# A change to a kernel

A Trainium2 kernel in Tile. Each change is traced through the code before it is run; then its result is given, and at the end why.

## The inputs

The reference program's inputs, by name, type and shape:

~~~text
x: float32 [16, 192, 64, 64]
L0_conv_m0: float32 [192, 3, 1]
L0_conv_m1: float32 [192, 3, 3]
L0_conv_m2: float32 [192, 3, 3]
L0_conv_m3: float32 [192, 1, 3]
L0_conv_b0: float32 [192, 3, 1]
L0_conv_b1: float32 [192, 3, 1]
L0_conv_b2: float32 [192, 3, 1]
L0_conv_b3: float32 [192, 1, 1]
L0_conv_f0: float32 [192, 3, 1]
L0_conv_f1: float32 [192, 3, 1]
L0_conv_f2: float32 [192, 3, 1]
L1_conv_W: float32 [192, 960]
L1_conv_b: float32 [192]
L2_conv_x_proj_weight: float32 [4, 38, 192]
L2_conv_dt_projs_weight: float32 [4, 192, 6]
L2_conv_dt_projs_bias: float32 [4, 192]
L2_conv_A_logs: float32 [768, 16]
L2_conv_Ds: float32 [768]
L3_conv_w3: float32 [192, 1, 3, 3]
L3_conv_w5: float32 [192, 1, 5, 5]
L3_conv_wh: float32 [192, 1, 1, 7]
L3_conv_wv: float32 [192, 1, 7, 1]
L3_conv_pw: float32 [192, 192]
L3_conv_gamma: float32 [192]
L3_conv_beta: float32 [192]
~~~

## The kernel

This version passes the check below. Parts that the changes do not touch are left out, as marked.

~~~python
from contextlib import ExitStack
import numpy as np
import concourse.bass as bass
import concourse.tile as tile
from concourse import mybir
from concourse.bass import ds
from concourse.masks import make_identity
from concourse._compat import with_exitstack
F32 = mybir.dt.float32
BF16 = mybir.dt.bfloat16
AF = mybir.ActivationFunctionType
ALU = mybir.AluOpType
AX = mybir.AxisListType
PSUM = bass.MemoryType.PSUM
DRAM = bass.MemoryType.DRAM
P = 128
C = 192
NT = 3
HW = 64
L = HW * HW
BLOCKS = [(0, 0), (1, 0), (0, 1), (1, 1), (2, 1), (1, 2), (2, 2)]
INTO = [[(n, ji) for n, (ji, jo) in enumerate(BLOCKS) if jo == j] for j in range(NT)]
NG = 6
GR = 96
K, N, R = 4, 16, 6
LC = 1024
# ... lines 27 to 37 stand in the diff
    def __getattr__(self, name):
        call = getattr(self._engine, name)
        def run(*args, **kw):
            return self._tc.keep_in_program_order(call(*args, **kw))
        return run
class _Engines:
    def __init__(self, tc, in_order):
        nc = tc.nc
        of = (lambda e: _InOrder(tc, e)) if in_order else (lambda e: e)
        self.pe, self.act, self.dve = of(nc.tensor), of(nc.scalar), of(nc.vector)
        self.gps, self.sp = of(nc.gpsimd), of(nc.sync)
# ... lines 49 to 67 left out
def conv_preact_kernel(ctx: ExitStack, tc: tile.TileContext, a: dict):
# ... lines 69 to 72 left out
    def row_tiles(ap):
        return ap.rearrange("(j p) l -> p j l", p=P)
    dram = ctx.enter_context(tc.tile_pool(name="dram", bufs=1, space=DRAM))
    x1_d = dram.tile([NT * P, L], F32, name="x1_d")
    S = HW + 6
    x3_d = dram.tile([npair, NT, P, S, S], F32, name="x3_d")
    z_d = dram.tile([npair, NT * P, L], F32, name="z_d")
# ... lines 80 to 83 left out
    const = ctx.enter_context(tc.tile_pool(name="const", bufs=1))
    ident = const.tile([P, P], F32, name="ident")
    make_identity(nc, ident)
    BP = 96
    pick = const.tile([BP, 2 * N], BF16, name="pick")
    pick_mix = const.tile([BP, N, 2, 64], BF16, name="pick_mix")
    for part in range(3):
        rows = slice(32 * part, 32 * part + 32)
        nc.vector.tensor_copy(pick[rows, :], ident[rows, rows])
    for half in range(2):
        nc.vector.tensor_copy(
            pick_mix[:, :, half, :],
            pick[:, N * half : N * half + N].unsqueeze(2).to_broadcast([BP, N, 64]),
        )
    def load(name, shape, pool=const):
        t = pool.tile(shape, F32, name="t_" + name, tag="t_" + name)
# ... lines 100 to 108 stand in the diff
    b1c = load("b1c", [P, NT])
    wc = const.tile([P, NT, 7, 7], F32, name="wc")
    one_c = const.tile([P, 1], F32, name="one_c")
# ... lines 112 to 118 stand in the diff
    bias1 = const.tile([GR, NG, 2], F32, name="bias1")
    bias2 = const.tile([GR, NG, 2], F32, name="bias2")
    bias3 = const.tile([P, NT, 2], F32, name="bias3")
# ... lines 122 to 129 stand in the diff
        rows = shape[0]
        e = pool.tile([P] + shape[1:], F32, name="sp_e", tag="sp_e")[:rows]
        w1 = pool.tile([P] + shape[1:], F32, name="sp_w", tag="sp_w")[:rows]
        ln = pool.tile([P] + shape[1:], F32, name="sp_l", tag="sp_l")[:rows]
        nc.scalar.activation(e, v, AF.Abs, bias=bias)
        nc.scalar.activation(o, v, AF.Relu, bias=bias)
        nc.scalar.activation(e, e, AF.Exp, scale=-1.0)
        nc.scalar.activation(ln, e, AF.Ln, bias=1.0)
        nc.vector.tensor_scalar(w1, e, 1.0, -1.0, ALU.add, ALU.add)
        nc.gpsimd.tensor_tensor(e, e, w1, ALU.subtract)
        nc.gpsimd.tensor_tensor(ln, ln, e, ALU.add)
        nc.gpsimd.tensor_tensor(o, o, ln, ALU.add)
    exp_and_ln()
    nc.scalar.activation(a_neg, a_neg, AF.Exp)
    nc.vector.tensor_scalar(a_neg, a_neg, -1.0, None, ALU.mult)
    with tc.tile_pool(name="prep", bufs=1) as prep, tc.tile_pool(
        name="prep_ps", bufs=2, space=PSUM
    ) as pps:
# ... lines 148 to 173 left out
        for i, (src, dst) in enumerate(((bias0, bias1), (bias1, bias2))):
# ... lines 175 to 197 left out
        for g in range(NG):
# ... lines 199 to 211 left out
            for o, n, m, b in ((0, GR, w2, 1), (GR, 32, w23, 1), (P + GR, 32, w3[:, g, :], 2)):
                nc.vector.tensor_scalar(wt[:, g, o : o + n], m, tf[:, b, g : g + 1], None, ALU.mult)
# ... lines 214 to 225 left out
        ):
            nc.vector.tensor_tensor(part, part, w, ALU.add)
        for j in range(NT):
            diag = prep.tile([P, PE_TAPS, P], F32, name="diag", tag="diag", bufs=2)
            for t, (ty, tx) in enumerate(TAPS[:PE_TAPS]):
                nc.gpsimd.tensor_scalar(
                    diag[:, t, :], ident, wc[:, j, ty, tx : tx + 1], None, ALU.mult
                )
            nc.sync.dma_start(out=diag_d[:, j, :, :], in_=diag)
    class Made:
        def __init__(self, n):
            def d(name, shape, dtype=F32):
# ... lines 238 to 250 stand in the diff
    inside = slice(3, 3 + HW)
    nc.gpsimd.memset(X, 0.0)
    def rows_of(at, n):
        return X[:, 3 + at // HW : 3 + (at + n) // HW, inside]
    def image(ap):
        return ap.rearrange("p (h w) -> p h w", w=HW)
    def columns(ap):
        return ap.rearrange("p (h w) -> p w h", w=HW)
    def normalise(eng, o, v, gm, rstd, j):
        eng.tensor_scalar(o, v, gm[:, j : j + 1], rstd[:, j : j + 1], ALU.subtract, ALU.mult)
    def on_scalar(E, o, v, less, rstd, j):
        E.act.activation(o, v, AF.Identity, bias=less[:, j : j + 1])
        E.act.activation(o, o, AF.Copy, scale=rstd[:, j : j + 1])
    class Banks:
        def __init__(self, pool, many):
            self._pool, self._turn, self._many = pool, 0, many
        def __call__(self, name, which=None):
# ... lines 268 to 274 stand in the diff
        d2 = stat.tile([P, NT], F32, name="d2", tag="d2")
        half = stat.tile([P, NT], F32, name="half", tag="half")
        aside = E.in_order
        small = E.gps if aside else E.dve
        small.memset(half, -0.5)
        for j in tiles:
            E.dve.bn_aggr(mv[:, j, :], st[:, j, :, :].rearrange("p c s -> p (c s)"))
        mean, d2, half, mv = mean[:, :m], d2[:, :m], half[:, :m], mv[:, :m, :]
        gm, rstd = gm[:, :m], rstd[:, :m]
        if aside:
            E.act.copy(mean, mv[:, :, 0])
        else:
            E.dve.tensor_copy(mean, mv[:, :, 0])
        def mean_of(src):
            s = ps("gn_sum")
            for jo in tiles:
                into = [x for x in INTO[jo] if x[1] in tiles]
                for n, (b, ji) in enumerate(into):
                    E.pe.matmul(
                        s[:, jo : jo + 1],
                        grp[:, b, :],
                        src[:, ji : ji + 1],
# ... lines 297 to 301 left out
        s = yield from mean_of(mean)
        if aside:
            E.act.activation(gm, s, AF.Copy, scale=1.0 / 6.0)
        else:
            E.dve.tensor_scalar(gm, s, 1.0 / 6.0, None, ALU.mult)
        small.tensor_tensor(d2, mean, gm, ALU.subtract)
        small.tensor_tensor(d2, d2, d2, ALU.mult)
        small.tensor_tensor(d2, d2, mv[:, :, 1], ALU.add)
        yield
        s = yield from mean_of(d2)
        if aside:
            E.act.activation(d2, s, AF.Copy, scale=1.0 / 6.0)
            E.gps.tensor_scalar(d2, d2, 1e-5, None, ALU.add)
# ... lines 315 to 323 stand in the diff
                got = {}
                def load(u):
                    if u < 4 * NT:
                        j, c = divmod(u, 4)
                        got[u] = pool.tile([P, 1024], F32, name="f0x")
                        E.sp.dma_start(
                            out=got[u], in_=row_tiles(x_in[i])[:, j, 1024 * c : 1024 * c + 1024]
# ... lines 331 to 333 left out
                for u in range(4 * NT):
                    yield
                    load(u + 2)
                    j, c = divmod(u, 4)
                    x = got.pop(u)
                    def stats(x=x, j=j, c=c):
                        for h in range(2):
                            E.dve.bn_stats(
                                sts[0][:, j, 2 * c + h, :], x[:, 512 * h : 512 * h + 512]
                            )
                    E.later(stats)
            yield
            yield from group_norm(E, sts[0], stat, ps, gms[0], rstds[0])
            yield
# ... lines 348 to 355 stand in the diff
    def layer0(i, E, ps, deep, st, gm, rstd):
        with tc.tile_pool(name="l0w", bufs=1) as w_, tc.tile_pool(name="l0x", bufs=3) as xk, tc.tile_pool(
            name="l0", bufs=2
        ) as wk, tc.tile_pool(name="l0t", bufs=1) as tk:
            less = w_.tile([P, NT], F32, name="less")
            E.act.activation(less, gm, AF.Copy, scale=-1.0)
            wm = w_.tile([P, NG, P + GR], F32, name="wms")
            wt = w_.tile([GR, NG, 2 * P], F32, name="wts")
            E.sp.dma_start(out=wm, in_=wm_d)
            E.sp.dma_start(out=wt, in_=wt_d)
            biases = (bias0, bias1, bias2)
            last = slice(GR, P)
            def stream(chunks, no):
                xs, xns, m0s, lus, tails = {}, {}, {}, {}, []
                def load(at):
                    if at < len(chunks):
                        ci = chunks[at]
                        j, c = divmod(ci, 8)
                        xs[ci] = xk.tile([P, 512], F32, name="l0_x", tag=f"l0_x{no}")
                        E.sp.dma_start(
                            out=xs[ci], in_=row_tiles(x_in[i])[:, j, 512 * c : 512 * c + 512]
                        )
                def norm(at):
                    if at < len(chunks):
                        ci = chunks[at]
                        xns[ci] = wk.tile([P, 512], F32, name="l0_xn", tag=f"l0_xn{no}")
                        on_scalar(E, xns[ci], xs[ci], less, rstd, ci // 8)
# ... lines 383 to 386 left out
                        m0s[u] = wk.tile([P, 2, 512], F32, name="m0", tag=f"m0{no}")
# ... lines 388 to 397 left out
                def add(o, w, v):
                    E.pe.matmul(o, w, v, start=False, stop=True, skip_group_check=True)
                def out(ci, q, p, s):
                    rows = slice(32 * q, 32 * q + 32)
                    E.act.activation(
# ... lines 403 to 405 left out
                        bias=bias3[rows, ci // 8, s : s + 1],
# ... lines 407 to 439 left out
                def first(u, s):
                    if u < len(units):
# ... lines 442 to 444 left out
                        tanh(v, v, 0, g, s, scale=sp0[:, g : g + 1])
                def close(before):
                    if before is not None:
                        ci, q, g, ba, t2 = before
                        for s in (1, 0):
                            add(ba[s], wt[:, g, P:], t2[:, s, :])
# ... lines 451 to 460 left out
                for s in range(2):
                    first(0, s)
                yield "l0"
                before = None
                for u, (ci, q) in enumerate(units):
# ... lines 466 to 468 left out
                    m0 = m0s.pop(u)
                    if q == 0:
                        lus[ci] = wk.tile([P, 2, 512], F32, name="lu", tag=f"lu{no}")
                    close(before)
                    x_rows(u + 1)
                    yield "l0"
# ... lines 475 to 481 stand in the diff
                    if q == 1:
                        norm(at + 1)
                    yield "l0"
                    for s in (1, 0):
                        advance()
                        E.pe.matmul(ba[s], wm[:, g, GR:], m0[:, s, :], start=True, stop=True)
                        add(ba[s], wt[:, g, :P], t1[:, s, :])
                        first(u + 1, s)
                        tanh(t2[:, s, :], ba[s][:GR], 2, g, s)
                        if q == 3 and s == 0:
                            load(at + 2)
                            xns.pop(ci)
                        yield "l0"
                    before = ci, q, g, ba, t2
# ... lines 496 to 500 left out
            streams = [stream(list(range(n, 8 * NT, 3)), n) for n in range(3)] if deep else [
                stream(list(range(8 * NT)), 0)
            ]
            while streams:
                kind = None
                for g in list(streams):
                    kind = next(g, streams)
                    if kind is streams:
                        streams.remove(g)
                if streams:
                    yield kind
# ... lines 512 to 518 stand in the diff
            xps, xrs, after = {}, {}, []
            def rows(c):
                return max(8 * c - 1, 0), min(8 * c + 9, HW)
            def load(c):
                if c < 8:
                    r0, r1 = rows(c)
                    xp = xps[c] = xk.tile([P, NT, 10, 66], F32, name="l1_xp")
                    E.gps.memset(xp[:, :, :, 0:1], 0.0)
                    E.gps.memset(xp[:, :, :, 65:66], 0.0)
                    if c == 0:
                        E.gps.memset(xp[:, :, 0, 1:65], 0.0)
                    if c == 7:
                        E.gps.memset(xp[:, :, 9, 1:65], 0.0)
                    for j in range(NT):
                        E.sp.dma_start(
# ... lines 534 to 546 stand in the diff
                    v = xps[c][:, j, r0 - 8 * c + 1 : r1 - 8 * c + 1, 1:65]
                    normalise(E.gps, v, v, gm, rstd, j)
            def done(c, jo, p):
                x = xrs.pop((c, jo))
                yield
                yield
                E.dve.scalar_tensor_tensor(x, p, b1c[:, jo : jo + 1], x, ALU.add, ALU.add)
                yield
                E.later(lambda: E.dve.bn_stats(st[:, jo, c, :], x))
                E.sp.dma_start(out=row_tiles(o.x2)[:, jo, 512 * c : 512 * c + 512], in_=x)
                yield
            def advance():
                for g in list(after):
# ... lines 560 to 566 stand in the diff
                yield
            for c in range(8):
                at = 0
                for jo in range(NT):
                    p = ps("l1_p")
                    n, last = 0, 5 * len(INTO[jo]) - 1
                    for b, ji in INTO[jo]:
                        for s, (dy, dx) in enumerate(((0, 0), (0, 1), (0, -1), (1, 0), (-1, 0))):
                            E.pe.matmul(
                                p,
                                w1[:, b, s, :],
                                xps[c][:, ji, 1 + dy : 9 + dy, 1 + dx : 65 + dx],
                                start=(n == 0),
                                stop=(n == last),
                            )
                            n += 1
# ... lines 583 to 590 stand in the diff
                            advance()
                    after.append(done(c, jo, p))
            while after:
                yield
                advance()
            yield
    def project(o, E, ps):
        with tc.tile_pool(name="pjw", bufs=1) as w_, tc.tile_pool(name="pjx", bufs=3) as xk:
            less = w_.tile([P, NT], F32, name="less")
            E.act.activation(less, o.gm, AF.Copy, scale=-1.0)
            proj = w_.tile([P, NT, 2 * P + K * RD], F32, name="projs")
            E.sp.dma_start(out=proj, in_=a["proj"])
            xns = {}
            def load(c):
                if c < 8:
                    xns[c] = xk.tile([P, NT, 512], F32, name="pj_x")
                    for j in range(NT):
                        E.sp.dma_start(
                            out=xns[c][:, j, :],
                            in_=row_tiles(o.x2)[:, j, 512 * c : 512 * c + 512],
                        )
            after = []
            def norm(c, j):
                if c < 8:
                    on_scalar(E, xns[c][:, j, :], xns[c][:, j, :], less, o.rstd, j)
            def done(to, c, m, p):
                yield
# ... lines 618 to 624 stand in the diff
                    if next(g, after) is after:
                        after.remove(g)
            load(0)
            load(1)
# ... lines 629 to 633 left out
            for c in range(8):
                for at, (to, d0, m) in enumerate(
                    ((o.b, 0, P), (o.c, P, P), (o.dt, 2 * P, K * RD))
                ):
                    p = ps("pj_p")[:m]
                    for j in range(NT):
                        E.pe.matmul(
                            p, proj[:, j, d0 : d0 + m], xns[c][:, j, :], start=(j == 0), stop=(j == NT - 1)
# ... lines 642 to 645 left out
                    after.append(done(to, c, m, p))
                xns.pop(c)
                load(c + 2)
            while after:
                yield
                advance()
            yield
    def split(o, E):
# ... lines 654 to 660 stand in the diff
                    bts[m] = two.tile([P, LC], F32, name="bt")
                    E.sp.dma_start(out=bts[m][64:128, :], in_=o.b[64:128, LC * m : LC * m + LC])
            def load_dt(m):
                if m < NC_:
                    dts[m] = one.tile([2 * RD, LC], F32, name="dtn")
                    E.sp.dma_start(
                        out=dts[m].rearrange("p (h w) -> p h w", w=LC // HW),
                        in_=image(o.dt[: 2 * RD, :])[:, :, 16 * m : 16 * m + 16],
                    )
            load(0)
            load_dt(0)
            for _ in range(5):
                yield
            for m in range(NC_):
# ... lines 675 to 685 stand in the diff
                E.sp.dma_start(out=o.dtp[:, cs], in_=dt)
                load_dt(m + 1)
                for part in range(3):
                    h = one.tile([P, LC], BF16, name="part", tag=f"part{part}")
                    E.act.copy(h, bt)
                    if part < 2:
                        E.gps.tensor_tensor(bt, bt, h, ALU.subtract)
                    yield
                    for at, k in enumerate(ORDER):
                        E.sp.dma_start(
                            out=o.bp[k, 32 * part : 32 * part + 32, cs],
                            in_=h[32 * at : 32 * at + 32, :],
                        )
                yield
    def load_bp(sp, o, k, at):
# ... lines 701 to 706 stand in the diff
        for h in range(2):
            sp.dma_start(
                out=dt[32 * h : 32 * h + RD, :],
# ... lines 710 to 720 stand in the diff
    def load_first(o):
        k = ORDER[0]
# ... lines 723 to 753 stand in the diff
                    for m in range(NC_):
# ... lines 755 to 761 stand in the diff
                return v[:, at // HW : (at + n) // HW, :]
            def next_bp(t):
                if t < T:
                    j, k, at, first = todo[t]
                    bps[t] = load_bp(E.sp, o, k, at)
            def next_dt(t):
# ... lines 768 to 773 stand in the diff
                    E.sp.dma_start(out=xns[j], in_=row_tiles(o.x2)[:, j, :])
            less = p3.tile([P, NT], F32, name="less")
            E.act.activation(less, o.gm, AF.Copy, scale=-1.0)
            def norm_xn(j, part):
# ... lines 778 to 792 stand in the diff
                    1: ((0, slice(0, 64)), (1, slice(64, P))),
# ... lines 794 to 808 stand in the diff
                made[t] = delta, du
            def decay(s):
                t, n = divmod(s, N)
                j, k, at, first = todo[t]
                dA = dAs[s] = da.tile([P, LC], F32, name="dA")
                E.table(TANH)
                E.act.activation(dA, made[t][0], AF.Exp, scale=a_neg[:, k, j, n : n + 1])
            def spread(s):
                t, n = divmod(s, N)
                j, k, at, first = todo[t]
                pbt = pbs[s] = pb.tile([P, LC], F32, name="pbt")
                w = [
                    pick[:, n : n + 1].to_broadcast([BP, P]),
                    pick_mix[:, n, :, :].rearrange("p a b -> p (a b)"),
                    pick[:, N + n : N + n + 1].to_broadcast([BP, P]),
                ][j]
                for c in range(LC // 512):
                    cs = slice(512 * c, 512 * c + 512)
                    E.pe.matmul(pbt[:, cs], w, bps[t][:, cs], start=True, stop=True)
            def product(s):
                E.dve.tensor_tensor(pbs[s], made[s // N][1], pbs[s], ALU.mult)
            def scan(s):
                t, n = divmod(s, N)
# ... lines 832 to 882 stand in the diff
                elif k == 3:
                    of = [(ident, lambda: Xt[:, at : at + 512])]
                elif k == 2:
# ... lines 886 to 892 stand in the diff
                    E.later(lambda h=h: E.dve.bn_stats(st3[:, j, h, :], rows_of(512 * h, 512)))
# ... lines 894 to 906 stand in the diff
            gstep = iter(())
            gm0, rstd0, less0 = (p3.tile([P, NT], F32, name=f"first{n}") for n in range(3))
            def first_norm():
                yield from group_norm(E, st3, p3, ps, gm0, rstd0, range(2))
                E.act.activation(less0[:, 0:1], gm0[:, 0:1], AF.Copy, scale=-1.0)
            gn0 = first_norm()
# ... lines 913 to 930 stand in the diff
                    decay(s + 3)
                if s + 2 < total:
# ... lines 933 to 957 stand in the diff
                    E.between()
            E.between()
            for _ in gn0:
                pass
            return less0, rstd0
    def layer3(i, st3, less0, rstd0, o_next):
        E = _Engines(tc, False)
        with tc.tile_pool(name="l3s", bufs=1) as stat, tc.tile_pool(name="l3z", bufs=2) as zk, tc.tile_pool(
            name="l3w", bufs=1
        ) as w_, tc.tile_pool(name="l3", bufs=2) as wk, tc.tile_pool(name="l3gap", bufs=1) as gap, tc.tile_pool(
            name="l3x", bufs=1
# ... lines 969 to 977 stand in the diff
            for r in range(0, HW, 16):
                v = xps[0][:, 3 + r : 19 + r, inside]
                on_scalar(E, v, v, less0, rstd0, 0)
            pw = load("pw", [P, len(BLOCKS), P], w_)
            loaded = load_first(o_next) if o_next is not None else None
            gm = stat.tile([P, NT], F32, name="gm")
            rstd = stat.tile([P, NT], F32, name="rstd")
            banks = lambda name: pz.tile([P, 512], F32, name=name, tag="ps")
            for _ in group_norm(E, st3, stat, banks, gm, rstd):
                pass
            for j in range(1, NT):
                v = xps[j][:, inside, inside]
                normalise(nc.vector, v, v, gm, rstd, j)
            zst = stat.tile([P, NT, 8, 6], F32, name="zst")
            def window(j, c, rows, tap):
                return xps[j][:, c + tap[0] : c + tap[0] + rows, tap[1] : tap[1] + HW]
# ... lines 994 to 996 left out
            begun = None
            for c in range(4):
                if c == 2 and o_next is not None:
                    begun = begin(o_next, loaded, lambda: pt.tile([P, 1024], F32, name="l3_p"))
                ys = []
                for j in range(NT):
                    g = wk.tile([P, 1024], F32, name="l3_g")
                    for tap in TAPS[PE_TAPS:own]:
                        first = tap is TAPS[PE_TAPS]
                        m = g if first else wk.tile([P, 1024], F32, name="l3_m", bufs=3)
                        nc.scalar.activation(
                            image(m), window(j, 16 * c, 16, tap), AF.Copy, scale=factor(j, tap)
# ... lines 1009 to 1011 left out
                    ps = pt.tile([P, 1024], F32, name="l3_p")
                    for h in range(2):
                        cs = slice(512 * h, 512 * h + 512)
# ... lines 1015 to 1022 left out
                    for half in range(2):
                        for r in range(2):
                            rows = slice(64 * r, 64 * r + 64)
                            h = (half + r) % 2
                            cs = slice(512 * h, 512 * h + 512)
# ... lines 1028 to 1041 left out
                for jo in range(NT):
                    z = zk.tile([P, 1024], F32, name="z")
                    for h in range(2):
                        ps = pz.tile([P, 512], F32, name="zp", tag="ps")
# ... lines 1046 to 1063 left out
    def pair(i, q, more, begun):
        with tc.tile_pool(name="st3", bufs=1) as p3:
            st3 = p3.tile([P, NT, 8, 6], F32, name="st3")
            nxt = None if more is None else (more, sets[1 - q])
            first = scans(i, sets[q], p3, st3, begun, nxt)
            return layer3(i, st3, *first, None if more is None else sets[1 - q])
    with tc.tile_pool(name="f_ps", bufs=1, space=PSUM) as ps:
        for _ in front(0, sets[0], _Engines(tc, False), Banks(ps, 8), True):
            pass
    with tc.tile_pool(name="b_ps", bufs=1, space=PSUM) as ps:
        begun = begin(sets[0], load_first(sets[0]), lambda: ps.tile([P, LC], F32, name="b_v"))
    for i in range(npair):
        begun = pair(i, i % 2, i + 1 if i + 1 < npair else None, begun)
    with tc.tile_pool(name="fin", bufs=1) as fin, tc.tile_pool(
        name="fin_ps", bufs=1, space=PSUM
    ) as fps:
        same = load("same", [P, NT, NT, P], fin)
# ... lines 1081 to 1089 left out
        scale = fin.tile([P, NT], F32, name="scale")
# ... lines 1091 to 1093 left out
        def over_images(src):
            nc.vector.tensor_reduce(acc, src.rearrange("p i j -> p j i"), AX.X, ALU.add)
            ps = fps.tile([P, NT], F32, name="over", tag="over")
# ... lines 1097 to 1106 left out
        ps = over_images(zs[:, :, :, 0])
# ... lines 1108 to 1113 left out
        ps = over_images(dev)
# ... lines 1115 to 1119 left out
        with tc.tile_pool(name="last", bufs=3) as lp:
# ... lines 1121 to 1145 left out
def _layout(v):
# ... lines 1147 to 1174 left out
    for b in range(2):
        of = slice(b * C, (b + 1) * C)
# ... lines 1177 to 1198 left out
    same = (row[:, None] == row[None, :]).astype(f).reshape(NT, P, NT, P)
# ... lines 1200 to 1218 left out
~~~

## The check

Each version is built for the chip and then run in the instruction-level simulator with its race detector on. The run must end, and the outputs must be finite and agree with the reference within bounds. A version can fail by a data race, a semaphore race, a deadlock, NaN or inf, wrong values, a read of memory that it has not written, or a refusal by the build. The simulator fills memory that was never written with NaN and refuses most reads of bytes that still belong to an earlier tile. Tile gives a tile its slot at its first write; tiles of one tag take their slots in the order in which the code first writes them, while other ready work may be reordered; a deadlock over slots is found when the kernel is built. The race detector takes semaphore waits and drains, with what follows from them, as order. Queue order serves between TensorE's matmuls and transposes, except in the row-tile case below; on another engine it does not order a compute instruction's write after an earlier compute instruction's read, whatever the distance. It also counts as data races, when nothing orders them, two engines on one PSUM bank and 32-partition quadrant, reads included; two matmuls from different row tiles of one tiling mode into one bank and quadrant; and two Pool instructions in which different Q7 cores both read or both write the same 16 partitions, the cores being counted from each operand's start partition. A wait on an engine's compute instruction covers its earlier compute instructions. Most reads of SBUF or PSUM bytes last written under another tensor's name are refused, padding included.

## Change 1, to the kernel above

~~~diff
--- before.py
+++ after.py
@@ -27,11 +27,11 @@
 NC_ = L // LC
 ORDER = (1, 3, 0, 2)
 RD = 2 * R
-LATE = 4
+SUM = 6
 TAPS = [(3, 0), (3, 6), (0, 3), (6, 3)] + [(y, x) for y in range(1, 6) for x in range(1, 6)]
 PE_TAPS = 8
 GP_TAPS = 8
-GAP = 25
+GAP = 17
 class _InOrder:
     def __init__(self, tc, engine):
         self._tc, self._engine = tc, engine
@@ -100,9 +100,6 @@
         nc.sync.dma_start(out=t, in_=a[name])
         return t
     grp = load("grp", [P, len(BLOCKS), P])
-    dtw = const.tile([32 + RD, K, NT, P], F32, name="t_dtw")
-    for r in (0, 32):
-        nc.sync.dma_start(out=dtw[r : r + RD], in_=a["dtw"])
     dtb = load("dtb", [P, K, NT])
     a_neg = load("alog", [P, K, NT, N])
     dsk = load("dsk", [P, K, NT])
@@ -112,7 +109,6 @@
     minus_c = const.tile([P, 1], F32, name="minus_c")
     nc.vector.memset(one_c, 1.0)
     nc.vector.memset(minus_c, -1.0)
-    skip = const.tile([P, NT, P], F32, name="skip")
     tf = const.tile([GR, 3, NG], F32, name="tf")
     sp0 = const.tile([GR, NG], F32, name="sp0")
     bias0 = const.tile([GR, NG, 2], F32, name="bias0")
@@ -122,8 +118,6 @@
     nc.vector.tensor_tensor(dsk[:, 0, :], dsk[:, 0, :], dsk[:, 1, :], ALU.add)
     nc.vector.tensor_tensor(dsk[:, 2, :], dsk[:, 2, :], dsk[:, 3, :], ALU.add)
     nc.vector.tensor_tensor(dsk[:, 0, :], dsk[:, 0, :], dsk[:, 2, :], ALU.add)
-    for j in range(NT):
-        nc.vector.tensor_scalar(skip[:, j, :], ident, dsk[:, 0, j : j + 1], None, ALU.mult)
     def exp_and_ln():
         tc.keep_in_program_order(nc.scalar.preload_act_table_set("natural_log_exp_and_others"))
     def softplus(o, v, pool, shape, bias=0.0):
@@ -238,13 +232,14 @@
                 return dram.tile(shape, dtype, name=f"{name}{n}")
             self.x2 = d("x2_d", [NT * P, L])
             self.b = d("b_d", [P, L])
-            self.c = d("c_d", [P, L])
+            self.c = d("c_d", [NC_, P, LC])
             self.dt = d("dt_d", [K * RD, L])
             self.bp = d("bp_d", [K, BP, L], BF16)
-            self.cp = d("cp_d", [2 * 2 * N, L])
+            self.cp = d("cp_d", [NC_, 2 * 2 * N, LC])
             self.dtp = d("dtp_d", [2 * RD, L])
             self.gm = const.tile([P, NT], F32, name=f"gm{n}")
             self.rstd = const.tile([P, NT], F32, name=f"rstd{n}")
+            self.std = const.tile([P, NT], F32, name=f"std{n}")
     sets = [Made(n) for n in range(2)]
     over = ctx.enter_context(tc.tile_pool(name="over", bufs=1))
     X = over.tile([P, S, S], F32, name="X")
@@ -268,7 +263,7 @@
             if which is None:
                 which = self._turn = (self._turn + 1) % self._many
             return self._pool.tile([P, 512], F32, name=name, tag=f"ps{which}")
-    def group_norm(E, st, stat, ps, gm, rstd, tiles=range(NT)):
+    def group_norm(E, st, stat, ps, gm, rstd, tiles=range(NT), std=None):
         m = len(tiles)
         mv = stat.tile([P, NT, 2], F32, name="mv", tag="mv")
         mean = stat.tile([P, NT], F32, name="mean", tag="mean")
@@ -315,9 +310,11 @@
         else:
             E.dve.tensor_scalar(d2, s, 1.0 / 6.0, 1e-5, ALU.mult, ALU.add)
         E.gps.tensor_tensor(rstd, d2, half, ALU.pow)
+        if std is not None:
+            E.gps.tensor_tensor(std, d2, rstd, ALU.mult)
     def front(i, o, E, ps, deep):
         with tc.tile_pool(name="f_st", bufs=1) as stat:
-            sts = [stat.tile([P, NT, 8, 6], F32, name=f"fst{n}") for n in range(3)]
+            sts = [stat.tile([P, NT, 8, 6], F32, name=f"fst{n}") for n in range(2)]
             gms = [stat.tile([P, NT], F32, name=f"fgm{n}") for n in range(2)]
             rstds = [stat.tile([P, NT], F32, name=f"frstd{n}") for n in range(2)]
             with tc.tile_pool(name="f0", bufs=3) as pool:
@@ -348,8 +345,8 @@
             yield from layer0(i, E, ps, deep, sts[1], gms[0], rstds[0])
             yield from group_norm(E, sts[1], stat, ps, gms[1], rstds[1])
             yield
-            yield from layer1(o, E, ps, deep, sts[2], gms[1], rstds[1])
-            yield from group_norm(E, sts[2], stat, ps, o.gm, o.rstd)
+            yield from layer1(o, E, ps, deep, sts[0], gms[1], rstds[1])
+            yield from group_norm(E, sts[0], stat, ps, o.gm, o.rstd, std=o.std)
             yield
             yield from project(o, E, ps)
             yield from split(o, E)
@@ -475,7 +472,7 @@
                     advance()
                     ba = [ps(f"p{s}", 2 * no + s) for s in range(2)]
                     t1 = tk.tile([GR, 2, 512], F32, name="t1", tag=f"t1{no}")
-                    t2 = tk.tile([GR, 2, 512], F32, name="t2", tag=f"t2{no}")
+                    t2 = m0[:GR]
                     for s in (1, 0):
                         E.pe.matmul(ba[s][:GR], wm[:, g, :GR], m0[:, s, :], start=True, stop=True)
                         tanh(t1[:, s, :], ba[s][:GR], 1, g, s)
@@ -512,7 +509,7 @@
             yield
     def layer1(o, E, ps, deep, st, gm, rstd):
         with tc.tile_pool(name="l1w", bufs=1) as w_, tc.tile_pool(name="l1x", bufs=2) as xk, tc.tile_pool(
-            name="l1r", bufs=6
+            name="l1r", bufs=5
         ) as rk:
             w1 = w_.tile([P, len(BLOCKS), 5, P], F32, name="w1s")
             E.sp.dma_start(out=w1, in_=a["w1"])
@@ -534,13 +531,12 @@
                             out=xp[:, j, r0 - 8 * c + 1 : r1 - 8 * c + 1, 1:65],
                             in_=image(row_tiles(x1_d)[:, j, HW * r0 : HW * r1]),
                         )
-            def load_r(c):
+            def load_r(c, j):
                 if c < 8:
-                    for j in range(NT):
-                        xrs[c, j] = rk.tile([P, 512], F32, name="l1_xr")
-                        E.sp.dma_start(
-                            out=xrs[c, j], in_=row_tiles(x1_d)[:, j, 512 * c : 512 * c + 512]
-                        )
+                    xrs[c, j] = rk.tile([P, 512], F32, name="l1_xr")
+                    E.sp.dma_start(
+                        out=xrs[c, j], in_=row_tiles(x1_d)[:, j, 512 * c : 512 * c + 512]
+                    )
             def norm(c, j):
                 if c < 8:
                     r0, r1 = rows(c)
@@ -560,7 +556,8 @@
                     if next(g, after) is after:
                         after.remove(g)
             load(0)
-            load_r(0)
+            for j in range(NT):
+                load_r(0, j)
             yield
             for j in range(NT):
                 norm(0, j)
@@ -583,8 +580,8 @@
                             at += 1
                             if at == 4:
                                 load(c + 1)
-                            if at == 8:
-                                load_r(c + 1)
+                            if at in (8, 17, 27):
+                                load_r(c + 1, (8, 17, 27).index(at))
                             if at in (15, 20, 25):
                                 norm(c + 1, at // 5 - 3)
                             yield 0.57
@@ -618,7 +615,10 @@
                 yield
                 r = xk.tile([P, 512], F32, name="pj_r", tag="pj_r")[:m]
                 E.act.copy(r, p)
-                E.sp.dma_start(out=to[:, 512 * c : 512 * c + 512], in_=r)
+                cs = slice(512 * (c % 2), 512 * (c % 2) + 512)
+                E.sp.dma_start(
+                    out=to[c // 2, :, cs] if to is o.c else to[:, 512 * c : 512 * c + 512], in_=r
+                )
                 yield
             def advance():
                 for g in list(after):
@@ -654,7 +654,10 @@
         with tc.tile_pool(name="sp1", bufs=1) as one, tc.tile_pool(name="sp2", bufs=2) as two:
             nat = one.tile([P, L], F32, name="nat")
             E.sp.dma_start(out=nat[0:64, :], in_=o.b[0:64, :])
-            E.sp.dma_start(out=nat[64:128, :], in_=o.c[0:64, :])
+            E.sp.dma_start(
+                out=nat[64:128, :].rearrange("p (m l) -> p m l", l=LC),
+                in_=o.c[:, 0:64, :].rearrange("m p l -> p m l"),
+            )
             bts, dts = {}, {}
             def load(m):
                 if m < NC_:
@@ -675,11 +678,11 @@
                 load(m + 1)
                 cs = slice(LC * m, LC * m + LC)
                 bt = bts.pop(m)
-                ct = two.tile([P, LC], F32, name="ct")
+                ct = one.tile([P, LC], F32, name="ct")
                 for rows, to in ((slice(0, 64), bt), (slice(64, 128), ct)):
                     E.act.copy(image(to[rows, :]), columns(nat[rows, :])[:, 16 * m : 16 * m + 16, :])
                     yield
-                E.sp.dma_start(out=o.cp[:, cs], in_=ct[64:128, :])
+                E.sp.dma_start(out=o.cp[m], in_=ct[64:128, :])
                 dt = one.tile([2 * RD, LC], F32, name="dtt")
                 E.act.copy(image(dt), dts.pop(m).rearrange("p (h w) -> p w h", w=LC // HW))
                 yield
@@ -701,6 +704,11 @@
         bp = over.tile([BP, LC], BF16, name="bp", tag="bp", bufs=2)
         sp.dma_start(out=bp, in_=o.bp[k, :, at : at + LC])
         return bp
+    def load_dtw(sp, k, j):
+        w = over.tile([32 + RD, P], F32, name="dtw", tag="dtw", bufs=2)
+        for r in (0, 32):
+            sp.dma_start(out=w[r : r + RD, :], in_=a["dtw"][:, k, j, :])
+        return w
     def load_dt(sp, o, k, at):
         dt = over.tile([32 + RD, 512], F32, name="dt")
         src, r = (o.dtp, RD * (k // 2)) if k % 2 else (o.dt, RD * (2 + k // 2))
@@ -710,11 +718,11 @@
                 in_=src[r : r + RD, at + 512 * h : at + 512 * h + 512],
             )
         return dt
-    def make_delta(E, v, delta, dt, k, j):
+    def make_delta(E, v, delta, dt, w, k, j):
         for h in range(2):
             rows = slice(32 * h, 32 * h + RD)
             E.pe.matmul(
-                v[:, 512 * h : 512 * h + 512], dtw[rows, k, j, :], dt[rows, :], start=True, stop=True
+                v[:, 512 * h : 512 * h + 512], w[rows, :], dt[rows, :], start=True, stop=True
             )
         E.table(SOFTPLUS)
         E.act.activation(delta, v, AF.Softplus, bias=dtb[:, k, j : j + 1])
@@ -723,31 +731,33 @@
         xn = over.tile([P, L], F32, name="xn")
         nc.sync.dma_start(out=xn, in_=row_tiles(o.x2)[:, 0, :])
         dt = load_dt(nc.sync, o, k, 0)
-        return xn, load_bp(nc.sync, o, k, 0), dt
+        return xn, load_bp(nc.sync, o, k, 0), dt, load_dtw(nc.sync, k, 0)
     def begin(o, loaded, psum):
         E = _Engines(tc, False)
         k = ORDER[0]
-        xn, bp, dt = loaded
+        xn, bp, dt, w = loaded
         normalise(nc.vector, xn, xn, o.gm, o.rstd, 0)
         delta = over.tile([P, LC], F32, name="delta", tag="delta", bufs=2)
-        make_delta(E, psum(), delta, dt, k, 0)
+        make_delta(E, psum(), delta, dt, w, k, 0)
         du = over.tile([P, LC], F32, name="du", tag="du", bufs=2)
         nc.gpsimd.tensor_tensor(image(du), image(delta), columns(xn)[:, : LC // HW, :], ALU.mult)
-        return xn, bp, delta, du
+        return xn, bp, w, delta, du
     def scans(i, o, p3, st3, begun, nxt):
         E = _Engines(tc, True)
         with ExitStack() as es:
             def pool(name, bufs, **kw):
                 return es.enter_context(tc.tile_pool(name=name, bufs=bufs, **kw))
             one = pool("l2one", 1)
-            hp = pool("l2h", 8)
+            hp = pool("l2h", 5)
             da = pool("l2a", 3)
-            cp = pool("l2c", 4)
+            cp = pool("l2c", 3)
             sp_ = pool("l2s", 3)
             pb = pool("l2_pb", 2, space=PSUM)
             py = pool("l2_py", 1, space=PSUM)
             ps = Banks(pool("l2_ps", 1, space=PSUM), 2)
             Xt = one.tile([P, L], F32, name="Xt")
+            skip = one.tile([P, NT, P], F32, name="skip")
+            gain = one.tile([P, NT], F32, name="gain")
             todo = []
             for j in range(NT):
                 for k in ORDER:
@@ -755,7 +765,7 @@
                         todo.append((j, k, (m if k < 2 else NC_ - 1 - m) * LC, m == 0))
             T = len(todo)
             total = T * N
-            xns, xcs, state, bps, dts, made, ysum = {}, {}, {}, {}, {}, {}, {}
+            xns, dtws, state, bps, dts, made, ysum = {}, {}, {}, {}, {}, {}, {}
             cbs, dAs, pbs, hs = {}, {}, {}, {}
             def seq(t, k, at, n):
                 v = image(t) if k % 2 == 0 else columns(t)
@@ -768,6 +778,8 @@
                 if t < T:
                     j, k, at, first = todo[t]
                     dts[t] = load_dt(E.sp, o, k, at)
+                    if first:
+                        dtws[j, k] = load_dtw(E.sp, k, j)
             def load_xn(j):
                 if j < NT:
                     xns[j] = over.tile([P, L], F32, name="xn")
@@ -778,15 +790,10 @@
                 if j < NT:
                     v = xns[j][:, LC * part : LC * part + LC]
                     on_scalar(E, v, v, less, o.rstd, j)
-            def load_xc(t):
-                if t < T and todo[t][1] == 0:
-                    j, k, at, first = todo[t]
-                    xcs[t] = one.tile([P, LC], F32, name="xc")
-                    E.sp.dma_start(out=xcs[t], in_=row_tiles(o.x2)[:, j, at : at + LC])
-            def load_c(s):
-                t, n = divmod(s, N)
+            def load_c(u):
+                t, n = divmod(2 * u, N)
                 j, k, at, first = todo[t]
-                cb = cbs[s] = cp.tile([P, LC], F32, name="cb")
+                cb = cbs[u] = cp.tile([P, 2 * LC], F32, name="cb")
                 src, row = (o.c, 64 + 16 * k) if k % 2 == 0 else (o.cp, 16 * (k - 1))
                 for b, rows in {
                     0: ((0, slice(0, P)),),
@@ -794,15 +801,15 @@
                     2: ((1, slice(0, P)),),
                 }[j]:
                     r = row + N * b + n
+                    two = src[at // LC, r : r + 2, :].rearrange("r l -> (r l)").unsqueeze(0)
                     E.sp.dma_start(
-                        out=cb[rows, :],
-                        in_=src[r : r + 1, at : at + LC].to_broadcast([rows.stop - rows.start, LC]),
+                        out=cb[rows, :], in_=two.to_broadcast([rows.stop - rows.start, 2 * LC])
                     )
             def step_rest(t):
                 j, k, at, first = todo[t]
                 v = py.tile([P, LC], F32, name="v", tag="ysum")
                 delta = over.tile([P, LC], F32, name="delta", tag="delta", bufs=2)
-                make_delta(E, v, delta, dts.pop(t), k, j)
+                make_delta(E, v, delta, dts.pop(t), dtws[j, k], k, j)
                 yield
                 du = over.tile([P, LC], F32, name="du", tag="du", bufs=2)
                 E.gps.tensor_tensor(image(du), image(delta), seq(xns[j], k, at, LC), ALU.mult)
@@ -832,51 +839,67 @@
                 j, k, at, first = todo[t]
                 if (j, k) not in state:
                     state[j, k] = sp_.tile([P, N], F32, name="state")
-                dA, pbt, cb = dAs.pop(s), pbs.pop(s), cbs.pop(s)
+                dA, pbt = dAs.pop(s), pbs.pop(s)
                 back = k >= 2
                 flip = slice(None, None, -1) if back else slice(None)
-                h = hs[s] = hp.tile([P, LC], F32, name="h")
+                u, of = divmod(s, 2)
+                if of == 0:
+                    hs[u] = hp.tile([P, 2 * LC], F32, name="h")
+                h = hs[u][:, LC * of : LC * of + LC]
                 v = state[j, k][:, n : n + 1]
                 E.dve.tensor_tensor_scan(
                     h[:, flip], dA[:, flip], pbt[:, flip], 0.0 if first else v, ALU.mult, ALU.add
                 )
                 E.act.copy(v, h[:, 0:1] if back else h[:, LC - 1 : LC])
-                E.gps.tensor_tensor(h, h, cb, ALU.mult)
-                if n % 4 == 1:
-                    E.gps.dma_start(out=h, in_=hs[s - 1], accum_op=ALU.add)
+                if of:
+                    E.gps.tensor_tensor(hs[u], hs[u], cbs.pop(u), ALU.mult)
+                    if u % 2:
+                        E.gps.dma_start(out=hs[u], in_=hs[u - 1], accum_op=ALU.add)
             def add_up(s):
-                t, n = divmod(s, N)
-                if s < 0:
-                    return
-                j, k, at, first = todo[t]
-                if n % 4 == 0:
+                turn = (s - SUM - 3) % 4
+                if turn < 2:
+                    t, n = divmod(s - SUM - turn, N)
+                    if t < 0:
+                        return
+                    u = (s - SUM - turn) // 2
+                    if n == 3 and turn == 0:
+                        ysum[t] = py.tile([P, LC], F32, name="ysum", tag="ysum")
                     for c in range(LC // 512):
-                        for w, v in images(t, n // 4 - 1, 512 * c):
-                            E.pe.matmul(
-                                ysum[t][:, 512 * c : 512 * c + 512], w, v, start=False, stop=False
-                            )
-                    return
-                h = hs.pop(s)
-                if n % 4 == 1:
-                    hs.pop(s - 1)
-                if n == 1:
-                    ysum[t] = py.tile([P, LC], F32, name="ysum", tag="ysum")
-                for c in range(LC // 512):
-                    cs = slice(512 * c, 512 * c + 512)
-                    E.pe.matmul(
-                        ysum[t][:, cs], ident, h[:, cs], start=(n == 1), stop=(n == N - 1)
-                    )
-                if n == N - 1:
-                    if k % 2:
-                        E.act.copy(Xt[:, at : at + LC], ysum.pop(t))
-                    else:
-                        E.act.copy(rows_of(at, LC), image(ysum.pop(t)))
+                        cs = slice(512 * c, 512 * c + 512)
+                        E.pe.matmul(
+                            ysum[t][:, cs],
+                            ident,
+                            hs[u][:, LC * turn + 512 * c : LC * turn + 512 * c + 512],
+                            start=(n == 3 and turn == 0),
+                            stop=(n == N - 1 and turn == 1),
+                        )
+                    if turn:
+                        hs.pop(u)
+                        hs.pop(u - 1)
+                        if n == N - 1:
+                            j, k, at, first = todo[t]
+                            if k % 2:
+                                E.act.copy(Xt[:, at : at + LC], ysum.pop(t))
+                            elif k == 0:
+                                E.act.activation(
+                                    rows_of(at, LC),
+                                    image(ysum.pop(t)),
+                                    AF.Identity,
+                                    bias=o.gm[:, j : j + 1],
+                                )
+                            else:
+                                E.act.copy(rows_of(at, LC), image(ysum.pop(t)))
+                else:
+                    t, n = divmod(s - SUM - turn, N)
+                    if t >= 0 and n in (3, 7):
+                        c = 512 * (turn - 2)
+                        for w, v in images(t, n // 4, c):
+                            E.pe.matmul(ysum[t][:, c : c + 512], w, v, start=False, stop=False)
             def images(t, which, c):
                 j, k, at, first = todo[t]
                 at += c
                 if k == 0:
                     of = [
-                        (ident, lambda: xcs[t][:, c : c + 512]),
                         (skip[:, j, :], lambda: xns[j][:, at : at + 512]),
                         (ident, lambda: columns(Xt)[:, at // HW : at // HW + 8, :]),
                     ]
@@ -886,7 +909,7 @@
                     of = [(ident, lambda: rows_of(at, 512))]
                 else:
                     of = []
-                return [(w, v()) for w, v in of[which : which + 1]] if which >= 0 else []
+                return [(w, v()) for w, v in of[which : which + 1]]
             def finish(j, c):
                 yield
                 for h in range(2 * c, 2 * c + 2):
@@ -894,13 +917,16 @@
                     yield
                 r0, r1 = (0 if c == 0 else 3 + 16 * c), (S if c == NC_ - 1 else 19 + 16 * c)
                 E.sp.dma_start(out=x3_d[i, j][:, r0:r1, :], in_=X[:, r0:r1, :])
-            xns[0], bps[0], *made[0] = begun
+            xns[0], bps[0], dtws[0, ORDER[0]], *made[0] = begun
             next_dt(1)
             for s in range(3):
                 decay(s)
+            load_c(0)
             for s in range(2):
-                load_c(s)
                 spread(s)
+            E.gps.tensor_tensor(gain, dsk[:, 0, :], o.std, ALU.add)
+            for j in range(NT):
+                E.act.activation(skip[:, j, :], ident, AF.Copy, scale=gain[:, j : j + 1])
             fr = front(*nxt, E, ps, False) if nxt is not None else iter(())
             credit = 0
             fin = iter(())
@@ -913,18 +939,16 @@
             for s in range(total):
                 t, n = divmod(s, N)
                 j, k, at, first = todo[t]
-                if s + 2 < total:
-                    load_c(s + 2)
+                if s % 2 == 0 and s + 2 < total:
+                    load_c(s // 2 + 1)
                 if n == 2:
                     next_bp(t + 1)
-                if n == 4:
+                if n == 8:
                     next_dt(t + 2)
-                if n == 11:
-                    load_xc(t + 1)
                 product(s)
                 E.between()
                 scan(s)
-                if n == 4:
+                if n == 7:
                     gstep = step_rest(t + 1) if t + 1 < T else iter(())
                     next(gstep, None)
                 if s + 3 < total:
@@ -933,25 +957,25 @@
                     spread(s + 2)
                 if (t + 2) % (K * NC_) == 0 and n == 14:
                     load_xn(j + 1)
-                if (t + 1) % (K * NC_) == 0 and 5 <= n < 5 + NC_:
-                    norm_xn(j + 1, n - 5)
-                if n > 4:
+                if (t + 1) % (K * NC_) == 0 and n in (4, 5, 8, 9):
+                    norm_xn(j + 1, (4, 5, 8, 9).index(n))
+                if n > 7:
                     next(fin, None)
                 if t == T - 1 and n > 2:
                     next(gn0, None)
-                if n == 3:
-                    add_up(s - LATE)
-                    if s >= LATE and todo[t - 1][1] == ORDER[-1]:
+                if n == 6:
+                    add_up(s)
+                    if t and todo[t - 1][1] == ORDER[-1]:
                         fin = finish(todo[t - 1][0], todo[t - 1][2] // LC)
-                elif n == 10:
+                elif n == 11:
                     next(gstep, None)
-                credit = min(credit, 0) + (n != 5)
+                credit = min(credit, 0) + (n != 8)
                 while credit > 0.01:
                     cost = next(fr, None)
                     credit -= cost if isinstance(cost, float) else 1
-                if n != 3:
-                    add_up(s - LATE)
-            for s in range(total - LATE, total):
+                if n != 6:
+                    add_up(s)
+            for s in range(total, total + SUM + 1):
                 add_up(s)
             for g in (finish(NT - 1, todo[-1][2] // LC), fr):
                 for _ in g:
@@ -969,9 +993,10 @@
         ) as xk, tc.tile_pool(name="l3_pt", bufs=2, space=PSUM) as pt, tc.tile_pool(
             name="l3_pz", bufs=4, space=PSUM
         ) as pz:
+            xp1 = gap.tile([P, S, S], F32, name="xp1")
             gap.tile([P, GAP * 256], F32, name="gap")
             diag = xk.tile([P, NT, PE_TAPS, P], F32, name="diag")
-            xps = [xk.tile([P, S, S], F32, name=f"xp{j}") for j in range(NT - 1)] + [X]
+            xps = [xk.tile([P, S, S], F32, name="xp0"), xp1, X]
             nc.sync.dma_start(out=xps[0], in_=x3_d[i, 0])
             nc.sync.dma_start(out=diag, in_=diag_d)
             nc.sync.dma_start(out=xps[1], in_=x3_d[i, 1])
~~~

### Trace

1. The diff in order.
 - `LATE` goes, `SUM = 6` comes, and `GAP` goes 25 to 17.
 - Const `dtw` and const `skip` go.
 - `o.c` and `o.cp` become `[NC_, rows, LC]`, and `o.std` is new.
 - `group_norm` may write `std`; layer1 reuses `sts[0]`.
 - `t2` becomes `m0[:GR]`; `l1_xr` has 5 slots and is loaded one j at a time.
 - Project and split use the new indices, and `ct` has one slot.
 - `load_dtw` uses tag `dtw` with 2 slots.
 - In `scans`: `h` and `cb` become `[P, 2*LC]` with 5 and 3 slots, `skip` and `gain` are local, `xc` goes, `add_up` is rewritten and the n constants move.
 - In layer3 `xp1` moves to pool `gap`.

2. `t2 = m0[:GR]`. Does the tanh overwrite an operand still needed? Half s of m0 is read by `wm[:, g, :GR]`, then by `wm[:, g, GR:]`, and only afterwards comes `tanh(t2[:, s, :], ...)`, whose input is `ba[s]`. The halves are disjoint. m0 has 2 slots per stream, and t2 of u is last read by `close(before)` in trip u+1, before unit u+2 is started by `x_rows(u + 2)`. Tile orders the write after the PE reads. The m0 allocation site's surroundings are left out, but every printed consumer fits.

3. `l1_xr`, 5 slots. INTO has 2, 3, 2 blocks, so `at` runs 1..35 with jo ending at 10, 25, 35. Tile (c+1,0) reuses the slot of (c-1,1), (c+1,1) that of (c-1,2), and (c+1,2), at 27, that of (c,0). `done(c,0)` issues its store about four advances after 10. Its `bn_stats` waits in `E.later` for `E.between()`, called every s, while front spends about two 0.57 steps per s; nothing in that bn_stats depends on the new load. No cycle.

4. `sts[0]` for layer1: its first contents are consumed by the group_norm before layer0, and the new writes come after layer0.

5. DRAM layout. Project writes `to[c // 2, :, cs]` with cs = 512*(c%2): c=0 gives [0, :, 0:512], c=7 gives [3, :, 512:1024]. Split reads `o.c[:, 0:64, :]` as p m l into 4096 columns of nat, the same positions as before. `o.cp[m]` is 64 by 1024, from `ct[64:128, :]`. In `load_c`, r tops out at 64+32+16+14 = 126 for k=2, so r:r+2 ends at 128; for k=3 it ends at 32+16+14+2 = 64. Two adjacent rows are contiguous, 2048 elements, states n and n+1. In bounds.

6. `h` pairs. s=0 writes the left half of hs[0], s=1 the right; the Pool multiply follows at s=1, after both halves and the state copies are traced. u=1 (n=2,3) is multiplied at s=3, then the accumulating DMA adds hs[0]. N is even and 8 pairs make a step, so u parity stays aligned. A DMA reading what Pool and DVE wrote is ordered by Tile's semaphores.

7. `add_up`. turn = (s-9)%4. s=9: turn 0, n=3, u=1, start on both banks. s=10: turn 1, right half, pops hs[1] and hs[0]. s=11 and 12: turns 2 and 3, images(t, 0, 0) and (…, 512). s=13: n=7. s=21: n=15; s=22: turn 1, stop and evacuation. All 16 states are summed once: four pairs of pairs, two halves each. The last s is total+6, and `range(total, total + SUM + 1)` ends there. Images which=0,1 run only for n=3,7, and the k=0 list now has exactly two entries. Before the start s-SUM-turn is negative, so t<0 and nothing runs.

8. Slots of h: hs[v] is written at s=2v, and one of the 5 slots is free for it if hs[v-5] and those before it are done. If v-5 is odd it is popped at 2(v-5)+8 = 2v-2; if even, its only late reader is the DMA at 2v-7. Both precede. cb: load u+1 at s=2u needs u-2, read at s=2u-3. Both close.

9. py has one slot shared by `v` and `ysum`. ysum[t-1] is evacuated at n=6 of t, v for t+1 is made at n=7 with Softplus traced there, ysum[t] starts at n=9. They alternate without overlap, so no cycle and no bank shared while read. `made[t+1]` arrives at n=11; the first decay needing it is at n=13.

10. Does Xt or X arrive before it is read? The last k=1 chunk lands at n=6 of the first k=3 step; its image read is at n=11. The same holds for k=0 into k=2. `finish` is created at n=6 after add_up and stepped from n=8. xn for the next j is loaded at n=14 of the step before last, after the final du read at n=11, and normalised at n=4,5,8,9 before du at n=11.

11. Arithmetic. `xc` carried raw x, and x = xn*sqrt(var+eps) + mean. `std = d2*rstd` is that root, since d2 holds var+eps; `gain = dsk + std`, and `bias=o.gm` enters once, in the k=0 evacuation, while k=2 adds X back. Equal to the old sum up to rounding. The front for the next pair writes the other set's std, so `gain` is safe.

12. `dtw`: DMA writes rows 0:12 and 32:44 and the matmuls read exactly those. The next weight is loaded at t=4m+2, n=8; the one it displaces is last read at t=4m-2. `begun` supplies (0, 1), and `dtws[0, ORDER[0]]` is that key. `dt` has one slot: dt t+2 loads at n=8, after the read at n=7.

13. Space, bytes per partition in scans with layer1. over: X 19600, xn 16384, bp 4096, dt 2048, delta 8192, du 8192, dtw 1024 = 59536. scans: Xt 16384, skip 1536, h 40960, dA 12288, cb 24576, small 204 = 95948. layer1: 17920+15840+10240 = 44000. Printed const is about 10100 and the statistics about 2000. Total about 211600 against about 212,800 (about 208 KiB, as the Trainium skill's SBUF page gives it). Padding takes part of the about 1,200 left. Split: nat 16384, bt 8192, ct, dtn and dtt 12288, parts 6144 = 43008, less. Layer0 sums to about 42300 before left-out tiles. Tight, not shown to exceed.

14. layer3: xk loses 19600, gap gains 19600-8192 = 11408; the total falls. xp1 is written whole by its DMA before it is read.

15. Skip build: Pool writes gain, ACT reads it as a `[P,1]` scale into SBUF; legal, and before any image at s=11.

16. Weighed: no access is unordered and no slot cycle appears. The riskiest new access is hs[v] reusing an odd pair's slot, closed by the pop at s=2v-2 at the latest; the remaining doubt is the space margin. The forecast is a pass.

Verdict before the run: it passes the check (chance of passing: 77 in 100).

### Result

The version passed the check.

## Why change 1 passed

A near version deadlocked:

~~~text
DeadlockException: Deadlock detected!
Tile l1_xr_13349 (needed by I-13350, InstDMACopy from kernel.py::41) is waiting for a slot of tag 'l1_xr' (without tag= or offset=, a tile's tag is its name) of pool 'l1r' (bufs=5); all of that tag's slots are held by l1_xr_13234, l1_xr_13236, l1_xr_13238, l1_xr_13345, l1_xr_13347.
Tile pbt_13502 (needed by I-13503, InstMatmult from kernel.py::41) is waiting for a slot of tag 'pbt' (without tag= or offset=, a tile's tag is its name) of pool 'l2_pb' (bufs=2); all of that tag's slots are held by pbt_13473, pbt_13488.
If the tiles on a line above must be live at the same time, raise bufs= for their tag or give some of them another tag.
[cut]
~~~

From that version to this one:

~~~diff
--- before.py
+++ after.py
@@ -532,11 +532,10 @@
                             in_=image(row_tiles(x1_d)[:, j, HW * r0 : HW * r1]),
                         )
-            def load_r(c):
+            def load_r(c, j):
                 if c < 8:
-                    for j in range(NT):
-                        xrs[c, j] = rk.tile([P, 512], F32, name="l1_xr")
-                        E.sp.dma_start(
-                            out=xrs[c, j], in_=row_tiles(x1_d)[:, j, 512 * c : 512 * c + 512]
-                        )
+                    xrs[c, j] = rk.tile([P, 512], F32, name="l1_xr")
+                    E.sp.dma_start(
+                        out=xrs[c, j], in_=row_tiles(x1_d)[:, j, 512 * c : 512 * c + 512]
+                    )
             def norm(c, j):
                 if c < 8:
@@ -558,5 +557,6 @@
                         after.remove(g)
             load(0)
-            load_r(0)
+            for j in range(NT):
+                load_r(0, j)
             yield
             for j in range(NT):
@@ -581,6 +581,6 @@
                             if at == 4:
                                 load(c + 1)
-                            if at == 8:
-                                load_r(c + 1)
+                            if at in (8, 17, 27):
+                                load_r(c + 1, (8, 17, 27).index(at))
                             if at in (15, 20, 25):
                                 norm(c + 1, at // 5 - 3)
~~~

The tightest new spot is `l1_xr` with five slots. In allocation order, tile (c+1, 2) takes the slot of (c, 0). Block jo=0 ends at `at` = 10. `done(c, 0, p)` then issues `scalar_tensor_tensor` at 13 and its store at 14, with the `bn_stats` following through `E.later`. In this version `load_r(c + 1, 2)` runs at 27, after those readers. Tiles (c+1, 0) at 8 and (c+1, 1) at 17 take the slots of (c-1, 1) and (c-1, 2), whose stores are issued by `at` = 4 of chunk c.

The near version loaded all three at `at == 8`. Then (c, 0..2) and (c+1, 0..1) hold five slots and (c+1, 2) needs a sixth, but the reads that free (c, 0) come later in the code, and `_InOrder` keeps the engines in program order. The store of (c, 0) also sits behind the blocked load on `E.sp`. The message shows this: `l1_xr_13349` waits while 13234, 13236, 13238 and 13345, 13347 hold the slots. That these are c = 0 and c = 1 is likely, as is that the `pbt` line is only a consequence. The deciding rule, slots taken at first write in code order with such cycles found at build, is the check's; the message confirms it.

On a chip. No chip run of this version is shown, and a pass in the simulator leaves that open.

The trace in hindsight. The forecast was right. Step 3 decided it: it placed (c+1,2) at 27 against a `done(c,0)` store about four advances after 10, the exact spacing the near version lacks. One false step: 15, "before any image at s=11". For t = 0, k is 1 and `images` gives an empty list, so nothing is issued there; the first image is at s = 75 (t = 4, k = 3) and `skip` is first read at s = 139 (t = 8), so the conclusion stands. Step 2 leans on left-out m0 lines, and step 13 on left-out layer0 tiles; the pass settles that the build found space. The printed byte sums recount correctly, 199484 before const and statistics.

To carry over. When a change cuts a tag's slots below what one batched load needs on top of the live tiles, number the allocations, find which old tile each new one displaces, and check that its last reader is issued earlier in the program than the new tile's first write.
